# A change to a kernel

A Trainium2 kernel in raw Bass. Each change is traced through the code before it is run; then its result is given, and at the end why.

## The inputs

From the reference program:

~~~python
kernel_name = 'mk_hybrid_d1_jaxref_r8_7b8462'
~~~

The reference program's inputs, by name, type and shape:

~~~text
L0_attn_a_x: float32 [2, 1024, 128]
L0_attn_a_Wq: float32 [128, 1024]
L0_attn_a_Wkv: float32 [128, 128]
L0_attn_a_Wout: float32 [1024, 128]
L0_attn_a_bout: float32 [128]
L0_attn_a_rel_emb: float32 [32, 16]
L0_attn_b_qkv_w: float32 [128, 384]
L0_attn_b_qkv_b: float32 [384]
L0_attn_b_w1_write: float32 [128, 64]
L0_attn_b_w2_write: float32 [128, 64]
L0_attn_b_w1_read: float32 [128, 64]
L0_attn_b_w2_read: float32 [128, 64]
L0_attn_b_kv_geo_w: float32 [128, 256]
L0_attn_b_out_w: float32 [128, 128]
L0_attn_b_out_b: float32 [128]
L0_attn_b_kv_gate: float32 []
L0_attn_b_mem_scale: float32 [16]
L0_attn_b_decay_logits: float32 [16]
L0_ffn_router_w: float32 [128, 8]
L0_ffn_w1: float32 [8, 128, 512]
L0_ffn_b1: float32 [8, 512]
L0_ffn_w2: float32 [8, 512, 128]
L0_ffn_b2: float32 [8, 128]
~~~

## The kernel

This version passes the check below. Parts that the changes do not touch are left out, as marked.

~~~python
import numpy as np
import concourse.bass as bass
from concourse import mybir
from contextlib import ExitStack
F32 = mybir.dt.float32
F32R = mybir.dt.float32r
BF16 = mybir.dt.bfloat16
I32 = mybir.dt.int32
ALU = mybir.AluOpType
ACT = mybir.ActivationFunctionType
AX = mybir.AxisListType
P = 128
BATCH, SEQ, D = 2, 1024, 128
TOK = BATCH * SEQ
TILES = TOK // P
QT = SEQ // P
BANK = 512
BLK = BANK // P
EPS = 1e-5
MASKED = 1e30
A_HEADS, A_DH = 16, 64
BUCKETS, MAX_DIST = 32, 128
BIAS_W = 2 * P
BIAS_M = P + BIAS_W - 1
B_HEADS, B_DH = 16, 8
GRP = 4
# ... lines 27 to 35 left out
        self.eng, self.sem, self.n = eng, sem, 0
# ... lines 37 to 40 left out
class Phase:
# ... lines 42 to 46 left out
    def sem(self, name):
        sem = self.ctx.enter_context(self.nc.semaphore(f"{self.name}_{name}"))
        self.used.append(sem)
        return sem
    def psum(self, name, shape):
        return self.ctx.enter_context(self.nc.psum_tensor(f"{self.name}_{name}", shape, F32))
    def sb(self, name, shape, dt=F32):
        return self.ctx.enter_context(self.nc.sbuf_tensor(f"{self.name}_{name}", shape, dt))
# ... lines 55 to 58 left out
        for sem in self.used:
            self.nc.sync.sem_clear(sem)
        return out
def dispatch(nc, name, X, stats, xn, xnT, ident, router, consts, slot, gate, xe_dram, sent, loads):
    upper, ones_bf, prio, spare_e, spare = consts
    NC = TILES // BLK
    with Phase(nc, name) as ph:
# ... lines 66 to 71 left out
        bank = [ph.psum(f"bank{i}", [P, BANK]) for i in range(NC)]
# ... lines 73 to 83 left out
        def _(pe):
# ... lines 85 to 96 left out
            def counts(c):
# ... lines 98 to 102 left out
                for i in range(c * BLK):
                    nc.tensor.matmul(out[:, 0:BLK, :], ones_bf[:, :], mask_bf[:, i:i + 1, :].to_broadcast([P, BLK, E]), start=False, stop=False)
# ... lines 105 to 117 left out
        def _(act):
            def deviation(k):
                act.wait_ge(var_ready, k + 1)
                rows = slice(parts[k].start, parts[k].stop)
                nc.scalar.activation(dev[:, rows], var[:, rows], ACT.Sqrt).then_inc(dev_ready, 1)
            def copy(c):
                act.wait_ge(turned, c + 1)
                b, at = c // (QT // BLK), 1 + (c % (QT // BLK)) * BANK
                nc.scalar.activation(xnT[:, b, at:at + BANK], bank[c][:, :], ACT.Copy).then_inc(copied, 1)
# ... lines 127 to 134 left out
        def _(dve):
            link = Chain(dve, chain)
            def wide(x):
                return x.unsqueeze(2).to_broadcast([P, BLK, E])
            def variance(k):
# ... lines 140 to 142 left out
                rows = slice(parts[k].start, parts[k].stop)
                nc.vector.tensor_scalar(var[:, rows], mv[:, rows, 1], EPS, None, ALU.add).then_inc(var_ready, 1)
            def inverse(k):
                rows = slice(parts[k].start, parts[k].stop)
                dve.wait_ge(dev_ready, k + 1)
                link(nc.vector.reciprocal(rstd[:, rows], dev[:, rows]))
            def normal(c):
                for i in range(c * BLK, (c + 1) * BLK):
                    nc.vector.tensor_scalar(xn[:, i, 0:D], X[:, i, :], mv[:, i, 0:1], rstd[:, i:i + 1],
                                            ALU.subtract, ALU.mult).then_inc(xn_ready, 1)
            def choose(c):
                dve.wait_ge(routed, c + 1)
                link(nc.vector.tensor_reduce(chunk(m1, c), chunk(logit, c), AX.X, ALU.max))
                nc.vector.tensor_tensor(chunk(rank, c), chunk(logit, c), wide(chunk(m1, c)), ALU.subtract).then_inc(ranked, 1)
                dve.wait_ge(ranked, c + 1)
                link(nc.vector.scalar_tensor_tensor(chunk(best, c), chunk(rank, c), 0.0, chunk(prio, c), ALU.is_equal, ALU.mult))
                link(nc.vector.tensor_reduce(chunk(m2, c), chunk(best, c), AX.X, ALU.max))
                nc.vector.tensor_tensor(chunk(mask_bf, c), chunk(best, c), wide(chunk(m2, c)), ALU.is_equal).then_inc(masked, 1)
                link(nc.vector.tensor_tensor(chunk(mask, c), chunk(best, c), wide(chunk(m2, c)), ALU.is_equal))
            def place(c):
                here = count[c % 2][:, 0:BLK, :]
                dve.wait_ge(counted, c + 1)
                nc.vector.scalar_tensor_tensor(chunk(kept, c), here, float(CAP), chunk(mask, c), ALU.is_le, ALU.mult)
                link(nc.vector.tensor_tensor(chunk(row, c), here, chunk(spare_e, c), ALU.subtract))
                link(nc.vector.tensor_tensor(chunk(row, c), chunk(row, c), chunk(kept, c), ALU.mult))
                link(nc.vector.tensor_reduce(chunk(found, c), chunk(row, c), AX.X, ALU.add))
                nc.vector.scalar_tensor_tensor(chunk(slot, c), chunk(found, c), -1.0, chunk(spare, c), ALU.add, ALU.add).then_inc(placed, 1)
# ... lines 170 to 186 left out
            link(nc.vector.reciprocal(m5[:, :], m4[:, :]))
            nc.vector.tensor_tensor(gate[:, :], m3[:, :], m5[:, :], ALU.mult)
        @block.gpsimd
        def _(pool):
            for i in range(TILES):
                if i % BLK == 0:
                    pool.wait_ge(placed, i // BLK + 1)
                pool.indirect_dma_start(out=xe_dram[:, :], out_offset=bass.IndirectOffsetOnAxis(ap=slot[:, i:i + 1], axis=0),
                                        in_=xn[:, i, :], in_offset=None).then_inc(sent, 16)
def attention_a(nc, name, xnT, wq, KH, KL, Vd, bias_near, woa, X, stats, ident, raw_0, QS_0, bias_loaded, biased, copies, beside):
    HS = 8
    SETS = BATCH * A_HEADS // HS
# ... lines 199 to 205 stand in the diff
        t = g % QT
        return t if g < GROUPS - QT else QT - 2 - t // 2 * 2 + t % 2
    def steps(g):
        return tile(g) + 1
    def place(g):
        n = g // QT
        return n // 2, n % 2
    def is_long(t):
        return steps(t // HS) > BLK
    def first_col(t):
        return 0 if is_long(t) else t // 2 % 2 * BANK
    def used_before(t):
        return t - 2 if is_long(t) or t < 4 or is_long(t - 2) else t - 4
    def near_cols(g):
# ... lines 220 to 226 stand in the diff
        for i in range(steps(g)):
            step_no[g, i] = len(step_no)
        steps_before.append(len(step_no))
    def in_turn(g, j):
        if 0 < g <= GROUPS:
# ... lines 232 to 239 stand in the diff
            yield "q", g + 1
    slot, kinds = {}, []
    for t in TICKS:
        for kind, key in in_turn(*t):
            slot[kind, key] = len(kinds)
            kinds.append((kind, key))
    with Phase(nc, name) as ph:
        score = [ph.psum(f"score{i}", [P, 2 * BANK]) for i in range(2)]
        bank = [ph.psum(f"slot{i}", [P, BANK]) for i in range(SLOTS_S)]
        o_ps = ph.psum("o", [P, BANK])
        QS = [QS_0, [ph.sb(f"QS1{c}", [P, BLK, P], F32R) for c in "ab"]]
# ... lines 251 to 265 stand in the diff
            return prob[g % 2]
        def emptied(u):
            kind, key = kinds[u]
            if kind == "a":
                return moved_a, step_no[key] + 1
            if kind == "b":
# ... lines 272 to 279 stand in the diff
            def open_slot(u):
                if u >= SLOTS_S:
                    pe.wait_ge(*emptied(u - SLOTS_S))
                return bank[u % SLOTS_S]
            def queries(g):
                b, s = place(g)
                dst = open_slot(slot["q", g])
                at = 1 + tile(g) * P
                for jj in range(BLK):
                    w = (s * BLK + jj) * 2 * A_DH
                    ins = nc.tensor.matmul(dst[:, jj * P:(jj + 1) * P], wq[:, w:w + 2 * A_DH], xnT[:, b, at:at + P],
                                           start=True, stop=True)
                ins.then_inc(slot_filled, 1)
            def scores(g, j):
                b, s = place(g)
                qt, t = tile(g), g * HS + j
                at_col = first_col(t)
                if used_before(t) >= 0 and (t >= 4 or is_long(t)):
                    pe.wait_ge(exp_done, used_before(t) + 1)
                if g and j < 2:
                    pe.wait_ge(queries_ready, 2 * (g - 1) + j + 1)
                for c0 in range(0, P * (qt + 1), BANK):
                    w = max(min(BANK, P * (qt + 1) - c0), 2 * P)
                    at = b * SEQ + c0
                    for k, part in enumerate((KH, KL)):
                        ins = nc.tensor.matmul(score[t % 2][:, at_col + c0:at_col + c0 + w], QS[g % 2][j % 2][:, j // 2, :],
                                               part[:, at:at + w], start=k == 0, stop=k == 1)
                    if k == 1 and c0 + BANK < P * (qt + 1):
                        ins.then_inc(first_done, 1)
                ins.then_inc(qk_done, 1)
# ... lines 310 to 316 stand in the diff
            def values(g, i):
                b, s = place(g)
                k = step_no[g, i]
                pe.wait_ge(moved_a, k + 1)
                pe.wait_ge(moved_b, k + 1)
                if i == 0 and g >= 1:
                    pe.wait_ge(scaled, g)
                for half in range(2):
# ... lines 325 to 337 stand in the diff
                pe.wait_ge(scaled, g + 1)
                if g == 0:
                    pe.wait_ge(biased, 1)
                for jj in range(BLK):
                    ins = nc.tensor.matmul(dst[:, 0:P], OT[g % 2][:, jj * P:(jj + 1) * P], woa[:, s * BLK + jj, :],
                                           start=jj == 0, stop=jj == BLK - 1)
                ins.then_inc(slot_filled, 1)
            for g, j in TICKS:
                if g < GROUPS:
                    scores(g, j)
                if j == 0 and g >= 2:
                    for i in range((steps(g - 2) - 1) // RUN * RUN, steps(g - 2)):
                        values(g - 2, i)
                if 0 < g <= GROUPS:
                    for i in steps_at(g - 1, j):
                        turn(g - 1, i, 0)
                        turn(g - 1, i, 1)
# ... lines 355 to 362 stand in the diff
                    queries(g + 1)
        @block.vector
        def _(dve):
            far_no = {t: i for i, t in enumerate(t for t in range(UNITS) if near_cols(t // HS) < P * steps(t // HS))}
            two_no = {t: i for i, t in enumerate(t for t in range(UNITS) if P * steps(t // HS) > BANK)}
            def row_max(g, j):
                b, s = place(g)
                t, nk = g * HS + j, P * steps(g)
                at = first_col(t)
# ... lines 372 to 375 left out
                if t >= HS:
                    dve.wait_ge(exp_done, t - HS + 1)
# ... lines 378 to 380 left out
                    nc.vector.tensor_reduce(least, score[t % 2][:, at:at + nk - win], AX.X, ALU.min).then_inc(far_done, 1)
                    dve.wait_ge(far_done, far_no[t] + 1)
                    dve.wait_ge(qk_done, t + 1)
                near = score[t % 2][:, at + nk - win:at + nk]
                nc.vector.tensor_tensor_reduce(out=near, in0=near, in1=bias_near[:, s * HS + j, BANK - win:], scale=1.0, scalar=least,
                                               op0=ALU.add, op1=ALU.min, accum_out=m_all[:, j:j + 1]).then_inc(max_done, 1)
            def move(g, i):
                k, u = step_no[g, i], slot["b", (g, i)]
                dve.wait_ge(slot_filled, u + 1)
# ... lines 390 to 406 stand in the diff
                dve.wait_ge(slot_filled, u + 1)
                if s == 0 and tile(g) == 0:
                    dve.wait_ge(biased, b + 1)
                if s:
                    dve.wait_ge(added, g // QT * QT - QT + tile(g) + 1)
                x = X[:, b * QT + tile(g), :]
                nc.vector.tensor_tensor(x, x, bank[u % SLOTS_S][:, 0:P], ALU.add).then_inc(added, 1)
                if s:
                    dve.wait_ge(added, g + 1)
                    nc.vector.bn_stats(stats[:, b * QT + tile(g), :], x)
            for g, j in TICKS:
# ... lines 418 to 429 stand in the diff
        def _(act):
            def copy_queries(g):
                u = slot["q", g]
                act.wait_ge(slot_filled, u + 1)
                if g >= 3:
                    act.wait_ge(queries_ready, 2 * (g - 2))
                nc.scalar.activation(raw[g % 2][:, :], bank[u % SLOTS_S][:, :], ACT.Copy, scale=scale).then_inc(copied, 1)
            def high_queries(g, half):
                own = OWN[half]
                act.wait_ge(copied, g)
                if g >= 2:
                    act.wait_ge(qk_done, (g - 1) * HS)
                nc.scalar.activation(QS[g % 2][half].rearrange("p j q -> p (j q)")[own, :], raw[g % 2][own, :], ACT.Copy).then_inc(high_done, 1)
            def exp(t):
                g, j = t // HS, t % HS
                nk, at = P * steps(g), first_col(t)
# ... lines 446 to 452 stand in the diff
                k, u = step_no[g, i], slot["a", (g, i)]
                act.wait_ge(slot_filled, u + 1)
# ... lines 455 to 466 stand in the diff
                    exp(t - 1)
# ... lines 468 to 475 stand in the diff
                    if g + 1 < GROUPS and j == QAT + 1 + half:
                        high_queries(g + 1, half)
# ... lines 478 to 510 stand in the diff
    HALF = BANK // P
    S_STEPS = tuple((qt, c) for qt in range(QT) for c in range(1 + qt // HALF))
    T_STEPS = tuple((c, kt) for c in range(SEQ // BANK) for kt in range((c + 1) * HALF))
    PER = len(S_STEPS)
    GROUPS = BATCH * NG
    STEPS = GROUPS * PER
    LAG = 10
    VW = V9.shape[-1]
    RING, SLOTS_S = 4, 3
# ... lines 520 to 547 left out
    slot, opened = {}, 0
    for n in range(-LAG, STEPS + 3):
        if n + LAG < STEPS:
            for a in range(GRP):
                slot["s", n + LAG, a] = opened
                opened += a % 2 or not is_small(n + LAG)
        for kind, k in (("max", turns_max(n)), ("out", turns_out(n))):
            if k is not None:
                slot[kind, k] = opened
                opened += 1
    with Phase(nc, name) as ph:
        st = ph.psum("st", [P, GRP, BANK])
        bank = [ph.psum(f"slot{i}", [P, BANK]) for i in range(SLOTS_S)]
        pv = ph.psum("pv", [P, BANK])
        probT = [ph.sb(f"probT{i}", [P, GRP, BANK]) for i in range(2)]
        OT = [ph.sb(f"OT{i}", [P, BANK]) for i in range(2)]
        shift = [ph.sb(f"shift{i}", [P, SEQ], F32R) for i in range(2)]
        least = [ph.sb(f"least{i}", [P, 2, GRP, QT]) for i in range(2)]
        both = ph.sb("both", [P, GRP, HALF])
        rinv = [ph.sb(f"rinv{i}", [P, HALF, GRP]) for i in range(2)]
        alone = [ph.sb(f"alone{i}", [P, GRP, P], F32R) for i in range(RING)]
        q_alone = ph.sem("q_alone")
        slot_filled, slot_free = ph.sem("slot_filled"), ph.sem("slot_free")
        joined, high, max_ready = ph.sem("joined"), ph.sem("high"), ph.sem("max_ready")
        shift_ready = ph.sem("shift_ready")
        st_done, exp_done, masked = ph.sem("st_done"), ph.sem("exp_done"), ph.sem("masked")
        pv_done, out_ready, inverted = ph.sem("pv_done"), ph.sem("out_ready"), ph.sem("inverted")
# ... lines 575 to 580 left out
        def place(m):
            G = m // PER
            return G // NG, G % NG
        @block.tensor
        def _(pe):
            def open_slot(u):
                if u >= SLOTS_S:
                    pe.wait_ge(slot_free, u - SLOTS_S + 1)
                return bank[u % SLOTS_S]
            def scores(m, a):
# ... lines 591 to 596 left out
                s = bank[slot["s", m, a] % SLOTS_S] if second else open_slot(slot["s", m, a])
                at, to = b * SEQ + c * BANK, second * (BANK // 2)
                wide = max(w, 2 * P)
                ins = nc.tensor.matmul(s[:, to:to + wide], alone[j % RING][:, a, :], KS4[:, g, at:at + wide], start=True, stop=True)
                if second or not is_small(m):
                    ins.then_inc(slot_filled, 1)
            def scores_t(n, pair):
                b, g = place(n)
                c, kt, lo = t_part(n)
                if n >= 1:
                    pe.wait_ge(exp_done, 2 * (n - 1) + pair + 1)
# ... lines 608 to 623 left out
            def values(n):
# ... lines 625 to 628 left out
                else:
                    pe.wait_ge(exp_done, 2 * n + 2)
# ... lines 631 to 636 left out
            def turn(u, blocks):
                dst = open_slot(u)
                for j in range(HALF):
                    ins = nc.tensor.transpose(dst[:, j * P:(j + 1) * P], blocks[:, j, :], ident[:, :])
                ins.then_inc(slot_filled, 1)
# ... lines 642 to 667 left out
        def _(dve):
            def row_least(m, a):
                qt, c, w = s_part(m)
                u = slot["s", m, a]
                dve.wait_ge(slot_filled, u + 1)
# ... lines 673 to 682 left out
            def finish_max(m):
                half = half_of(m)
                G = m // PER
                h = halves_before[m]
                dve.wait_ge(slot_free, slot["s", m, GRP - 1] + 1)
# ... lines 688 to 693 left out
                dst = cols[G % 2][:, half * HALF:(half + 1) * HALF, :].rearrange("p q (a r) -> p q a r", a=GRP)
                nc.vector.tensor_scalar(dst[:, :, :, 0].bitcast(F32R), found, -1.0, None, ALU.mult).then_inc(high, 1)
                dve.wait_ge(high, h + 1)
                nc.vector.scalar_tensor_tensor(dst[:, :, :, 1], found, -1.0, dst[:, :, :, 0], ALU.mult, ALU.subtract).then_inc(max_ready, 1)
            def place_shift(k):
                u, half = slot["max", k], half_of(k)
                dve.wait_ge(slot_filled, u + 1)
                if k // PER >= 2:
                    dve.wait_ge(st_done, 2 * ((k // PER - 2) * PER + (HALF if half == 0 else PER)))
# ... lines 703 to 706 left out
            def normalize(k):
# ... lines 708 to 710 left out
                dve.wait_ge(slot_filled, u + 1)
                got = bank[u % SLOTS_S][:, :].rearrange("p (j a r) -> p j a r", j=HALF, a=GRP)
                r = rinv[i % 2]
                nc.vector.reciprocal(r[:, :, :], got[:, :, :, B_DH]).then_inc(inverted, 1)
                dve.wait_ge(inverted, i + 1)
                at = b * QT + c * HALF
                dst = O_all[:, at:at + HALF, g * GRP * B_DH:(g + 1) * GRP * B_DH].rearrange("p j (a d) -> p j a d", a=GRP)
                nc.vector.tensor_tensor(dst, got[:, :, :, 0:B_DH], r[:, :, :].unsqueeze(3).to_broadcast([P, HALF, GRP, B_DH]),
                                        ALU.mult).then_inc(slot_free, 1)
# ... lines 720 to 731 left out
        def _(act):
            def exp(n, pair):
                c, kt, lo = t_part(n)
                act.wait_ge(st_done, 2 * n + pair + 1)
                if n >= 2:
                    act.wait_ge(pv_done, n - 1)
                two = slice(2 * pair, 2 * pair + 2)
                nc.scalar.activation(probT[n % 2][:, two, lo:], st[:, two, lo:], ACT.Exp, scale=-1.0).then_inc(exp_done, 1)
            for n in range(0, STEPS + 1):
# ... lines 741 to 743 left out
                if n >= 1 and ends_chunk(n - 1):
                    i = chunks_before[n - 1]
                    act.wait_ge(pv_done, n)
                    if i >= 2:
                        act.wait_ge(slot_filled, slot["out", chunk_ends[i - 2]] + 1)
                    nc.scalar.activation(OT[i % 2][:, :], pv[:, :], ACT.Copy).then_inc(out_ready, 1)
        @block.gpsimd
        def _(pool):
            def query_alone(j):
                b, g = j // QT // NG, j // QT % NG
                at = b * SEQ + j % QT * P
                if j >= RING:
                    last = max(m for m in range((j - RING) // QT * PER, ((j - RING) // QT + 1) * PER) if tile_of(m) == j - RING)
                    pool.wait_ge(slot_filled, slot["s", last, GRP - 1] + 1)
                nc.gpsimd.tensor_tensor(alone[j % RING][:, :, :], QS4[:, g, at:at + P].bitcast(F32).unsqueeze(1).to_broadcast([P, GRP, P]),
                                        hmask.unsqueeze(2).to_broadcast([P, GRP, P]), ALU.mult).then_inc(q_alone, 1)
            made = 0
            for n in range(-LAG, STEPS):
# ... lines 762 to 767 left out
                if n >= 0 and on_diagonal(n):
                    c, kt, lo = t_part(n)
                    for pair in range(2):
                        pool.wait_ge(exp_done, 2 * n + pair + 1)
# ... lines 772 to 774 left out
def project_out(nc, name, O_all, w_out, X, stats, ident):
    with Phase(nc, name) as ph:
        NC = TILES // BLK
# ... lines 778 to 800 left out
        def _(act):
            for c in range(NC):
                act.wait_ge(turned, c + 1)
                nc.scalar.activation(oT[c][:, :], pt[c][:, :], ACT.Copy).then_inc(moved, 1)
# ... lines 805 to 813 left out
def opening(nc, t, X, xn, xnT, tab, col, wkv, rel, g_sb, by_dist_dram, bias_near, upper_bf, ones_bf, KH, KL, Vd, wqa, raw, QS,
            wq_loaded, expand, expanded, load_bias):
    NC = TILES // BLK
    ident = col["ident"]
    lo, hi = COLS["bucket"]
    with Phase(nc, "open") as ph:
# ... lines 820 to 822 left out
        bank = [ph.psum(f"bank{i}", [P, BANK]) for i in range(2)]
# ... lines 824 to 833 left out
        OWN = [slice(0, A_DH), slice(A_DH, P)]
# ... lines 835 to 838 left out
        def _(sp):
# ... lines 840 to 842 left out
            sp.dma_start(ident, t["table"][:, 0:P]).then_inc(ident_loaded, 16)
# ... lines 844 to 857 left out
        def _(pool):
            nc.gpsimd.memset(bias_near[:, :, 0:BANK - BIAS_W], 0.0).then_inc(q_low, 1)
            for half in range(2):
                pool.wait_ge(q_low, half + 1)
                pool.wait_ge(q_high, half + 1)
                q, own, other = QS[half].rearrange("p j q -> p (j q)"), OWN[half], OWN[1 - half]
                nc.gpsimd.tensor_tensor(q[other, :], raw[own, :], q[own, :].bitcast(F32), ALU.subtract).then_inc(q_low, 1)
# ... lines 865 to 912 left out
        def _(act):
# ... lines 914 to 916 left out
            def copy(c):
                act.wait_ge(turned, c + 1)
                b, at = c // 2, 1 + (c % 2) * BANK
                nc.scalar.activation(xnT[:, b, at:at + BANK], bank[c % 2][:, :], ACT.Copy).then_inc(copied, 1)
            def move_keys(c):
                act.wait_ge(k_done, c + 1)
                nc.scalar.activation(KH[:, c * BANK:(c + 1) * BANK], kp[c % 2][:, :], ACT.Copy).then_inc(high, 1)
            def copy_queries():
                act.wait_ge(q_done, 1)
                nc.scalar.activation(raw[:, :], q_ps[:, :], ACT.Copy, scale=-(A_DH ** -0.5)).then_inc(q_copied, 1)
            def high_queries(half):
                own = OWN[half]
                act.wait_ge(q_copied, 1)
                nc.scalar.activation(QS[half].rearrange("p j q -> p (j q)")[own, :], raw[own, :], ACT.Copy).then_inc(q_high, 1)
# ... lines 931 to 944 left out
        def _(dve):
# ... lines 946 to 958 left out
            def normal(c):
                for i in range(c * BLK, (c + 1) * BLK):
                    nc.vector.tensor_scalar(xn[:, i, 0:D], X[:, i, :], mv[:, i, 0:1], rstd[:, i:i + 1],
                                            ALU.subtract, ALU.mult).then_inc(xn_ready, 1)
            def low_keys(c):
                part = slice(c * BANK, (c + 1) * BANK)
                dve.wait_ge(high, c + 1)
                nc.vector.tensor_tensor(KL[:, part], kp[c % 2][:, :], KH[:, part].bitcast(F32), ALU.subtract).then_inc(low, 1)
# ... lines 967 to 991 left out
def experts(nc, name, X, gate, b1T, w1, w2, b2, weights, sent, xe_dram, ye_dram, ident, out):
    with Phase(nc, name) as ph:
        RING = 2
# ... lines 995 to 1074 left out
        def _(act):
            def copy(e):
# ... lines 1077 to 1079 left out
                nc.scalar.activation(xeT[e % RING][:, :], t_ps[e % RING][:, :], ACT.Copy).then_inc(xeT_ready, 1)
# ... lines 1081 to 1096 left out
        def _(dve):
# ... lines 1098 to 1106 left out
            for e in range(E):
# ... lines 1108 to 1112 left out
                nc.vector.tensor_tensor(ye[e % RING][:, :, :], y_ps[e % RING][:, :, :],
                                        b2[:, e, :].unsqueeze(1).to_broadcast([P, 2, D]), ALU.add).then_inc(ye_ready, 1)
# ... lines 1115 to 1121 left out
def geometry(nc, X, stats, xn, xnT, w_geo, sel, decay_logits, scale_row, kv_gate, gate, ident, constants, w_q, q_bias, q_scale, QS4,
             w_kv, k_bias, v_bias, wob, boutb, q_rest, KS4, room):
    H = B_HEADS
    WT = 2 * QT
    NB = 6
    with Phase(nc, "geo") as ph:
        G_W, T_W = BATCH * 2 * QT * 8 * H, WT * 6 * H
        shared = ph.sb("shared", [P, G_W + 2 * T_W])
        G = shared[:, 0:G_W].rearrange("p (b f w t a c h) -> p b f w t a c h", b=BATCH, f=2, w=2, t=QT // 2, a=2, c=4)
# ... lines 1131 to 1135 left out
        L = L_room[:, :].rearrange("p (b n c h) -> p b n c h", b=BATCH, n=WT, c=6)
# ... lines 1137 to 1143 left out
        bank = [ph.psum(f"bank{i}", [P, BANK]) for i in range(NB)]
# ... lines 1145 to 1149 left out
        summed, inverted, scaled_read = ph.sem("summed"), ph.sem("inverted"), ph.sem("scaled_read")
# ... lines 1151 to 1157 left out
        NC = TILES // BLK
        zeroed, shifted, q_done, q_ready = ph.sem("zeroed"), ph.sem("shifted"), ph.sem("q_done"), ph.sem("q_ready")
        NG, NK = H // GRP, 3
        geo = [L_room[:, i * 2 * D:(i + 1) * 2 * D].rearrange("p (w h d) -> p w h d", w=2, h=H) for i in range(NK)]
        key = [L_room[:, (2 * NK + i) * D:(2 * NK + i + 1) * D].rearrange("p (h d) -> p h d", h=H) for i in range(NK)]
# ... lines 1163 to 1168 left out
        high_done, rep_done, k_done, k_moved = (ph.sem(n) for n in ("high_done", "rep_done", "k_done", "k_moved"))
        widened, rested = ph.sem("widened"), ph.sem("rested")
        def copies(i, r):
            return rep[i % NK][:, :, :, r:r + REP // 2, :].rearrange("p g a r d -> p (g a) r d")
# ... lines 1173 to 1180 left out
        def _(pool):
# ... lines 1182 to 1192 left out
            def read_scale(b):
                pool.wait_ge(inverted, b + 1)
                n2 = inv[:, b, 1, :, :]
                nc.gpsimd.tensor_tensor(n2, n2, scale_row[:, :].unsqueeze(1).to_broadcast([P, QT, H]), ALU.mult).then_inc(scaled_read, 1)
            constants()
            nc.gpsimd.tensor_copy(v_wide[:, :], v_bias[:, 0:1].to_broadcast([P, P])).then_inc(widened, 1)
# ... lines 1199 to 1201 left out
            for k in range(QK):
# ... lines 1203 to 1205 left out
                dst = QS4[:, g, t * BANK:(t + 1) * BANK]
                pool.wait_ge(q_ready, 2 * k + 2)
                nc.gpsimd.tensor_tensor(dst, dst.bitcast(F32), q_rest[:, g, t * BANK:(t + 1) * BANK], ALU.add).then_inc(rested, 1)
# ... lines 1209 to 1213 left out
        def _(pe):
# ... lines 1215 to 1256 left out
            def key_value(i):
# ... lines 1258 to 1262 left out
                nc.tensor.matmul(bank[i % NK][:, :], xnT[:, b, at:at + P], w_kv[:, :], start=True, stop=True).then_inc(kv_done, 1)
            def value_bias():
                pe.wait_ge(widened, 1)
                pe.wait_ge(kv_read, TILES - NK + 1)
                nc.tensor.matmul(bank[TILES % NK][:, 0:D], v_wide[:, :], wob, start=True, stop=True).then_inc(kv_done, 1)
# ... lines 1268 to 1315 left out
        def _(act):
# ... lines 1317 to 1320 left out
            def copy(c):
                act.wait_ge(x_turned, c + 1)
                b, at = c // 2, 1 + (c % 2) * BANK
                nc.scalar.activation(xnT[:, b, at:at + BANK], turns[c % 2], ACT.Copy).then_inc(copied, 1)
            def moved(u):
                act.wait_ge(g_done, u + 1)
                b, f, t = u // 4, u // 2 % 2, 2 * (u % 2)
                dst = G[:, b, f, :, t:t + 2, :, :, :].rearrange("p w t a c h -> p t w (a c h)")
                src = bank[u % NB][:, :].rearrange("p (t w k) -> p t w k", t=2, w=2)
                nc.scalar.activation(dst, src, ACT.Copy).then_inc(g_moved, 1)
# ... lines 1331 to 1352 left out
            def move_scores(b):
                act.wait_ge(scored, 3 * b + 3)
                rows = slice(64 * b, 64 * b + 64)
                nc.scalar.activation(turned_s[rows, :], acc[rows, :], ACT.Copy).then_inc(s_moved, 1)
# ... lines 1357 to 1384 left out
            for i in range(TILES + 2):
                if i < TILES:
# ... lines 1387 to 1389 left out
                    nc.scalar.activation(copies(i, 0).bitcast(F32R), key_copies(i), ACT.Copy).then_inc(high_done, 1)
                if i == 2:
                    act.wait_ge(rested, QK)
                if i >= 2:
                    act.wait_ge(k_done, i - 1)
                    nc.scalar.activation(KS4[:, :, (i - 2) * P:(i - 1) * P], k_ps[(i - 2) % NK][:, :].rearrange("p (g t) -> p g t", g=NG),
                                         ACT.Copy).then_inc(k_moved, 1)
        @block.vector
        def _(dve):
# ... lines 1399 to 1413 left out
            def normal(c):
                for i in range(c * BLK, (c + 1) * BLK):
                    nc.vector.tensor_scalar(xn[:, i, 0:D], X[:, i, :], mv[:, i, 0:1], rstd[:, i:i + 1],
                                            ALU.subtract, ALU.mult).then_inc(xn_ready, 1)
            def cross(b, halves):
# ... lines 1419 to 1427 left out
                dst = L[:, b, :, :, :].rearrange("p (w f t) c h -> p f w (t c h)", w=2, f=2)[:, halves]
                first, second = (x[:, n, :, :].rearrange("p (f w t) c h -> p f w (t c h)", w=2, t=QT // 2) for x in (T1, T2))
                nc.vector.tensor_tensor(dst, first, second, ALU.subtract).then_inc(lines, halves.stop - halves.start)
# ... lines 1431 to 1438 left out
            def write_products(b):
                line, scaled, out = L[:, b, 0:QT, :, :], T2[:, 0:QT, :, :], prod[0][:, b * QT:(b + 1) * QT, :, :]
# ... lines 1441 to 1466 left out
            def scan(b, g):
                j = b * 3 + g
                n, m = 4 * j, M[j % 2]
                for c in range(2):
                    dve.wait_ge(turned, n + c + 1)
                    nc.vector.tensor_tensor_scan(m[:, 1 + c * BANK:1 + (c + 1) * BANK], decay_b, bank[(n + c) % NB][0:ROWS, :],
                                                 0.0 if c == 0 else m[:, c * BANK:c * BANK + 1],
                                                 ALU.mult, ALU.add).then_inc(used, 1)
# ... lines 1475 to 1477 left out
                for c in range(2):
                    dve.wait_ge(turned, n + c + 3)
                    nc.vector.scalar_tensor_tensor(RM[j % 3][:, c * BANK:(c + 1) * BANK], bank[(n + 2 + c) % NB][0:ROWS, :],
                                                   row_decay[0:ROWS, 0:1], m[:, c * BANK:(c + 1) * BANK], ALU.mult, ALU.mult).then_inc(used, 1)
            def read_inverse(b):
                n2 = inv[:, b, 1, :, :]
                dve.wait_ge(summed, 4 * b + 4)
                nc.vector.reciprocal(n2, n2).then_inc(inverted, 1)
            def weigh(b):
                dve.wait_ge(scaled_read, b + 1)
                dve.wait_ge(flipped, b + 1)
                nc.vector.tensor_tensor(z[:, b * QT:(b + 1) * QT, :].rearrange("p (c j) h -> p c j h", c=2),
                                        flip[:, b, :, :].rearrange("p j (c k) -> p c j k", c=2)[:, :, :, 0:H],
                                        inv[:, b, 1, :, :].rearrange("p (c j) h -> p c j h", c=2), ALU.mult).then_inc(nz, 1)
# ... lines 1492 to 1497 left out
            def gated_geo(i):
                dve.wait_ge(kv_done, i + 1)
                nc.vector.tensor_tensor(geo[i % NK][:, :, :, :], kv_ps[i % NK][:, 2:4, :, :],
                                        gate[:, i, :].unsqueeze(1).unsqueeze(3).to_broadcast([P, 2, H, B_DH]), ALU.mult).then_inc(gated, 1)
# ... lines 1502 to 1505 left out
            def add_geo(i):
# ... lines 1507 to 1509 left out
                nc.vector.tensor_tensor(key[i % NK][:, :, :], key[i % NK][:, :, :], geo[i % NK][:, 0, :, :], ALU.add).then_inc(keyed, 1)
# ... lines 1511 to 1567 left out
COLS, at = {}, 0
for key, width in (("ident", P), ("upper", P), ("ones", P), ("window", P), ("prio", TILES * E), ("spare_e", TILES * E),
                   ("spare", TILES), ("sel", 3 * 32), ("hmask", GRP), ("qscale", 2), ("bucket", BIAS_M)):
# ... lines 1571 to 1573 left out
def tables():
# ... lines 1575 to 1598 left out
    for m in range(BIAS_M):
# ... lines 1600 to 1603 left out
        half = BUCKETS // 2
# ... lines 1605 to 1611 left out
def build(nc, t, out):
    ctx = ExitStack()
    with ctx:
        def sb(name, shape, dt=F32):
            return ctx.enter_context(nc.sbuf_tensor(name, shape, dt))
# ... lines 1617 to 1621 left out
        ident = col["ident"]
# ... lines 1623 to 1631 left out
        slot, gate = sb("slot", [P, TILES], I32), sb("gate", [P, TILES])
# ... lines 1633 to 1643 left out
        ph = attn.enter_context(Phase(nc, "setup"))
# ... lines 1645 to 1692 left out
        def copies(pool, what, b=None):
            if what == "clear":
                nc.gpsimd.memset(xn[:, :, 0:D], 0.0).then_inc(cleared, 1)
                pool.wait_ge(cleared, 1)
            elif what == "bias":
                pool.wait_ge(out_loaded, 32)
                mine = X[:, b * QT:(b + 1) * QT, :]
                nc.gpsimd.tensor_tensor(mine, mine, bouta[:, :].unsqueeze(1).to_broadcast([P, QT, D]), ALU.add).then_inc(biased, 1)
                pool.wait_ge(biased, b + 1)
            elif what == "weights":
                pool.wait_ge(late, 16 * LATE)
                nc.gpsimd.tensor_copy(w_kv[:, 0:2 * D], qkvw[:, D:]).then_inc(cleared, 1)
                nc.gpsimd.tensor_copy(w_kv[:, 2 * D:], geow[:, :]).then_inc(cleared, 1)
                nc.gpsimd.tensor_copy(w_q[:, :, :].rearrange("p g (a r d) -> p (g a) r d", a=GRP, r=REP),
                                      qkvw[:, 0:D].rearrange("p (h d) -> p h d", h=B_HEADS).unsqueeze(2).to_broadcast([P, B_HEADS, REP, B_DH])
                                      ).then_inc(cleared, 1)
                pool.wait_ge(cleared, 4)
            else:
                w_lines = geow[:, :].rearrange("p (w a c h) -> p w a c h", w=2, a=2, c=4)
                for i in range(4):
                    nc.gpsimd.tensor_copy(w_lines[:, i % 2, i // 2, :, :].rearrange("p c h -> p h c"),
                                          w_geo[:, i, :].rearrange("p (h c) -> p h c", c=4)).then_inc(cleared, 1)
                pool.wait_ge(cleared, 8)
        raw_0 = attn.enter_context(nc.sbuf_tensor("raw_0", [P, BANK], F32))
        QS_0 = [attn.enter_context(nc.sbuf_tensor(f"QS_0{c}", [P, BLK, P], F32R)) for c in "ab"]
# ... lines 1718 to 1738 left out
        with ExitStack() as a:
# ... lines 1740 to 1742 left out
            cols = [a.enter_context(nc.sbuf_tensor(f"cols{i}", [P, QT, P], F32)) for i in range(2)]
            QS4 = a.enter_context(nc.sbuf_tensor("QS4", [P, B_HEADS // GRP, TOK], F32R))
# ... lines 1745 to 1769 left out
def kernel(**inputs):
# ... lines 1771 to 1774 left out
    for name, a in list(inputs.items()) + [("table", tables())]:
        a = np.ascontiguousarray(a).reshape(np.shape(a) or (1,))
        key = f"in_{name}_dram"
# ... lines 1778 to 1786 left out
~~~

## The check

Each version is built for the chip and then run in the instruction-level simulator with its race detector on. The run must end, and the outputs must be finite and agree with the reference within bounds. A version can fail by a data race, a semaphore race, a deadlock, NaN or inf, wrong values, a read of memory that it has not written, or a refusal by the build. The simulator fills memory that was never written with NaN and refuses most reads of bytes that still belong to an earlier tile. The race detector takes semaphore waits and drains, with what follows from them, as order. Queue order serves between TensorE's matmuls and transposes, except in the row-tile case below; on another engine it does not order a compute instruction's write after an earlier compute instruction's read, whatever the distance. It also counts as data races, when nothing orders them, two engines on one PSUM bank and 32-partition quadrant, reads included; two matmuls from different row tiles of one tiling mode into one bank and quadrant; and two Pool instructions in which different Q7 cores both read or both write the same 16 partitions, the cores being counted from each operand's start partition. A wait on an engine's compute instruction covers its earlier compute instructions. Most reads of SBUF or PSUM bytes last written under another tensor's name are refused, padding included.

## Change 1, to the kernel above

~~~diff
--- before.py
+++ after.py
@@ -199,7 +199,7 @@
     GROUPS = SETS * QT
     UNITS = GROUPS * HS
     RING, SLOTS_S, RUN = 4, 3, 3
-    QAT, RAT, YAT = 2, 5, 3
+    QAT, YAT = 2, 3
     scale = -(A_DH ** -0.5)
     OWN = [slice(0, A_DH), slice(A_DH, P)]
     def tile(g):
@@ -220,7 +220,7 @@
         n = P * steps(g)
         return n - BANK if n - BANK >= BIAS_W else min(n, BIAS_W)
     def steps_at(g, j):
-        return [i for i in range(steps(g)) if 1 + i * (HS - 1) // steps(g) == j]
+        return [i for i in range(steps(g)) if 2 + i * (HS - 2) // steps(g) == j]
     TICKS = [(g, j) for g in range(GROUPS + 1) for j in range(HS)] + [(GROUPS + 1, j) for j in range(4)]
     step_no, steps_before = {}, [0]
     for g in range(GROUPS):
@@ -232,8 +232,6 @@
             for i in steps_at(g - 1, j):
                 yield "a", (g - 1, i)
                 yield "b", (g - 1, i)
-            if j == RAT:
-                yield "r", g - 1
         if 2 <= g and j == YAT:
             yield "y", g - 2
         if g + 1 < GROUPS and j == QAT:
@@ -251,15 +249,13 @@
         raw = [raw_0, ph.sb("raw1", [P, BANK])]
         prob = [ph.sb(f"prob{i}", [P, HS, SEQ - P * (1 - i)]) for i in range(2)]
         pts = [[ph.sb(f"pts{c}{i}", [P, BANK]) for i in range(RING)] for c in "ab"]
-        R = [ph.sb(f"R{i}", [P, BANK]) for i in range(2)]
         OT = [ph.sb(f"OT{i}", [P, BANK]) for i in range(2)]
-        wide = [ph.sb(f"wide{i}", [P, BANK]) for i in range(2)]
         m_far, m_all = ph.sb("m_far", [P, HS]), ph.sb("m_all", [P, HS])
         rowsum, rinv = [ph.sb(f"rowsum{i}", [P, HS]) for i in range(2)], [ph.sb(f"rinv{i}", [P, HS]) for i in range(2)]
         first_done, qk_done, far_done, max_done, exp_done = (ph.sem(n) for n in ("first_done", "qk_done", "far_done", "max_done", "exp_done"))
         slot_filled, moved_a, moved_b = ph.sem("slot_filled"), ph.sem("moved_a"), ph.sem("moved_b")
         copied, high_done, queries_ready = ph.sem("copied"), ph.sem("high_done"), ph.sem("queries_ready")
-        inverted, widened, spread = (ph.sem(n) for n in ("inverted", "widened", "spread"))
+        inverted, weighed = ph.sem("inverted"), ph.sem("weighed")
         summed, scaled, added = (ph.sem(n) for n in ("summed", "scaled", "added"))
         block = ph.block()
         def probs(g):
@@ -272,8 +268,6 @@
                 return moved_b, step_no[key] + 1
             if kind == "q":
                 return copied, key
-            if kind == "r":
-                return spread, key + 1
             return added, key + 1
         @block.tensor
         def _(pe):
@@ -310,7 +304,7 @@
             def turn(g, i, half):
                 dst = open_slot(slot["ab"[half], (g, i)])
                 if i == 0:
-                    pe.wait_ge(exp_done, (g + 1) * HS)
+                    pe.wait_ge(weighed, (g + 1) * HS)
                 for jj in range(BLK):
                     ins = nc.tensor.transpose(dst[:, jj * P:(jj + 1) * P], probs(g)[:, 2 * jj + half, i * P:(i + 1) * P], ident[:, :])
                 ins.then_inc(slot_filled, 1)
@@ -325,13 +319,6 @@
                     ins = nc.tensor.matmul(o_ps[OWN[half], :], Vd[:, b * QT + i, OWN[half]], pts[half][k % RING][:, :],
                                            start=i == 0, stop=i == steps(g) - 1, tile_position=(0, half * A_DH))
                 ins.then_inc(summed, 1)
-            def spread_inverse(g):
-                dst = open_slot(slot["r", g])
-                pe.wait_ge(widened, g + 1)
-                for jj in range(BLK):
-                    ins = nc.tensor.transpose(dst[:, jj * P:(jj + 1) * P],
-                                              wide[g % 2][:, jj * P:(jj + 1) * P], ident[:, :])
-                ins.then_inc(slot_filled, 1)
             def project(g):
                 b, s = place(g)
                 dst = open_slot(slot["y", g])
@@ -355,8 +342,6 @@
                         if i > 0 and i % RUN == 0:
                             for k in range(i - RUN, i):
                                 values(g - 1, k)
-                    if j == RAT:
-                        spread_inverse(g - 1)
                 if g >= 2 and j == YAT:
                     project(g - 2)
                 if g + 1 < GROUPS and j == QAT:
@@ -390,17 +375,17 @@
                 if k >= RING:
                     dve.wait_ge(summed, k - RING + 1)
                 nc.vector.tensor_copy(pts[1][k % RING][:, :], bank[u % SLOTS_S][:, :]).then_inc(moved_b, 1)
-            def invert(g):
-                dve.wait_ge(exp_done, (g + 1) * HS)
+            def invert(g, pair):
+                two = slice(2 * pair, 2 * pair + 2)
+                dve.wait_ge(exp_done, g * HS + 2 * pair + 2)
                 if g >= 2:
-                    dve.wait_ge(widened, g - 1)
-                nc.vector.reciprocal(rinv[g % 2][:, :], rowsum[g % 2][:, :]).then_inc(inverted, 1)
-            def scale_sums(g):
+                    dve.wait_ge(weighed, (g - 2) * HS + 2 * pair + 2)
+                nc.vector.reciprocal(rinv[g % 2][:, two], rowsum[g % 2][:, two]).then_inc(inverted, 1)
+            def keep_sums(g):
                 dve.wait_ge(summed, steps_before[g + 1])
-                dve.wait_ge(spread, g + 1)
                 if g >= 2:
                     dve.wait_ge(slot_filled, slot["y", g - 2] + 1)
-                nc.vector.tensor_tensor(OT[g % 2][:, :], o_ps[:, :], R[g % 2][:, :], ALU.mult).then_inc(scaled, 1)
+                nc.vector.tensor_copy(OT[g % 2][:, :], o_ps[:, :]).then_inc(scaled, 1)
             def add(g):
                 b, s = place(g)
                 u = slot["y", g]
@@ -418,12 +403,12 @@
                 if g < GROUPS:
                     row_max(g, j)
                 if j == 0 and g >= 2:
-                    scale_sums(g - 2)
+                    keep_sums(g - 2)
                 if 0 < g <= GROUPS:
                     for i in steps_at(g - 1, j):
                         move(g - 1, i)
-                    if j == 1:
-                        invert(g - 1)
+                if j % 2 == 0 and 0 < g * HS + j <= UNITS:
+                    invert((g * HS + j - 2) // HS, (j - 2) % HS // 2)
                 if g >= 2 and j == YAT:
                     add(g - 2)
         @block.scalar
@@ -446,7 +431,6 @@
                 act.wait_ge(max_done, t + 1)
                 if j == 0 and g >= 2:
                     act.wait_ge(slot_filled, slot["b", (g - 2, steps(g - 2) - 1)] + 1)
-                    act.wait_ge(inverted, g - 1)
                 nc.scalar.activation(probs(g)[:, j, 0:nk], score[t % 2][:, at:at + nk], ACT.Exp, bias=m_all[:, j:j + 1], scale=-1.0,
                                      accum_out=rowsum[g % 2][:, j:j + 1]).then_inc(exp_done, 1)
             def move(g, i):
@@ -455,12 +439,6 @@
                 if k >= RING:
                     act.wait_ge(summed, k - RING + 1)
                 nc.scalar.activation(pts[0][k % RING][:, :], bank[u % SLOTS_S][:, :], ACT.Copy).then_inc(moved_a, 1)
-            def spread_rows(g):
-                u = slot["r", g]
-                act.wait_ge(slot_filled, u + 1)
-                if g >= 2:
-                    act.wait_ge(scaled, g - 1)
-                nc.scalar.activation(R[g % 2][:, :], bank[u % SLOTS_S][:, :], ACT.Copy).then_inc(spread, 1)
             for g, j in TICKS:
                 t = g * HS + j
                 if 0 < t <= UNITS:
@@ -468,8 +446,6 @@
                 if 0 < g <= GROUPS:
                     for i in steps_at(g - 1, j):
                         move(g - 1, i)
-                    if j == RAT:
-                        spread_rows(g - 1)
                 if g + 1 < GROUPS and j == QAT:
                     copy_queries(g + 1)
                 for half in range(2):
@@ -478,33 +454,32 @@
         beside(block)
         @block.gpsimd
         def _(pool):
-            def split_queries(g):
-                for half in range(2):
-                    pool.wait_ge(high_done, 2 * (g - 1) + half + 1)
-                    q, own, other = QS[g % 2][half].rearrange("p j q -> p (j q)"), OWN[half], OWN[1 - half]
-                    if g - 1 + half:
-                        pool.wait_ge(queries_ready, 2 * (g - 1) + half)
-                    nc.gpsimd.tensor_tensor(q[other, :], raw[g % 2][own, :], q[own, :].bitcast(F32), ALU.subtract).then_inc(queries_ready, 1)
-                pool.wait_ge(queries_ready, 2 * g)
-            def widen(g):
-                pool.wait_ge(inverted, g + 1)
-                if g >= 2:
-                    pool.wait_ge(slot_filled, slot["r", g - 2] + 1)
-                nc.gpsimd.tensor_copy(wide[g % 2][:, :].rearrange("p (h d) -> p h d", h=HS),
-                                      rinv[g % 2][:, :].unsqueeze(2).to_broadcast([P, HS, A_DH])).then_inc(widened, 1)
+            def split_queries(g, half):
+                pool.wait_ge(high_done, 2 * (g - 1) + half + 1)
+                q, own, other = QS[g % 2][half].rearrange("p j q -> p (j q)"), OWN[half], OWN[1 - half]
+                if g - 1 + half:
+                    pool.wait_ge(queries_ready, 2 * (g - 1) + half)
+                nc.gpsimd.tensor_tensor(q[other, :], raw[g % 2][own, :], q[own, :].bitcast(F32), ALU.subtract).then_inc(queries_ready, 1)
+            def weigh(g, j):
+                pool.wait_ge(inverted, (g * HS + j) // 2 + 1)
+                p = probs(g)[:, j, 0:P * steps(g)]
+                nc.gpsimd.tensor_scalar(p, p, rinv[g % 2][:, j:j + 1], None, ALU.mult).then_inc(weighed, 1)
             copies(pool, "clear")
-            split_queries(1)
-            copies(pool, "bias", 0)
             for g in range(GROUPS):
-                widen(g)
-                if g + 2 < GROUPS:
-                    pool.wait_ge(widened, g + 1)
-                    split_queries(g + 2)
+                for j in range(HS):
+                    weigh(g, j)
+                    if g + 1 < GROUPS and j in (3, 5):
+                        pool.wait_ge(weighed, g * HS + j + 1)
+                        split_queries(g + 1, j // 2 - 1)
+                        pool.wait_ge(queries_ready, 2 * g + j // 2)
+                pool.wait_ge(weighed, (g + 1) * HS)
                 if g == 0:
+                    copies(pool, "bias", 0)
+                if g == 2:
                     copies(pool, "weights")
-                if g == 2:
+                if g == 5:
                     copies(pool, "bias", 1)
-                if g == 3:
+                if g == 6:
                     copies(pool, "lines")
 def attention_b(nc, name, QS4, KS4, V9, O_all, ident, hmask, ones_r, later, cols, bias_out):
     NG = B_HEADS // GRP
~~~

### Trace

1. The hunks, in order.
   - `RAT` goes. `steps_at` becomes `2 + i * (HS - 2) // steps(g)`, and the `"r"` slot kind goes from `in_turn` and `emptied`.
   - The buffers `R` and `wide` go. The semaphores `widened` and `spread` go, and `weighed` comes.
   - PE: `turn` waits `weighed` instead of `exp_done`; `spread_inverse` goes.
   - DVE: `invert` works by pairs of columns; `scale_sums` becomes `keep_sums`, a plain copy of `o_ps` to `OT`.
   - ACT: `exp` loses its wait on `inverted`; `spread_rows` goes.
   - Pool: `widen` goes. `weigh` multiplies `probs(g)` in place by `rinv`, `split_queries` runs by halves inside the group, and the `copies` calls move later.

2. Constants. SETS = 2*16/8 = 4, so GROUPS = 32 and UNITS = 256. With 1 step, `steps_at` gives j = 2. With 8 steps, i = 0..7 give 2, 2, 3, 4, 5, 5, 6, 7. Every i falls in j 2..7, so no turn is lost.

3. Slot numbering. Is the order of `in_turn` still the order in which PE opens slots? The generator yields a,b per step, then y at j = 3, then q at j = 2. PE issues turns, then `project`, then `queries`. DVE runs `move` before `add`, and ACT runs `move` before `copy_queries`. The orders agree without "r".

4. `invert` indices. Tick t = 2 gives (0, pair 0). Tick (g,0) gives ((8g-2)//8, 6//2) = (g-1, 3). Tick (32,0), t = 256, passes `<= UNITS` and gives (31, 3). The nth invert belongs to units 2n-2 and 2n-1, so `inverted >= (g * HS + j) // 2 + 1` in `weigh` names exactly the pair of unit (g,j). For (1,5) this is 13//2+1 = 7, and the seventh invert is t = 14, group 1, pair 2. That pair is columns 4 and 5, which is right.

5. Reads of `weigh`. Is `probs(g)[:, j, 0:P*steps(g)]` written first? `exp` writes `0:nk` with nk = P*steps(g). Pool waits on `inverted`, and DVE's reciprocal came after `exp_done >= g*HS + 2*pair + 2`, which covers both units. Width and order agree. The operands are fp32 in SBUF with a [P,1] fp32 scalar and no PSUM, so the Pool restriction in the Trainium skill's PSUM page is not touched.

6. The lost ACT wait `inverted, g - 1`. May `exp(g,j)` now overwrite `rowsum[g % 2]` before `invert(g-2)` has read it? At j = 0 ACT still waits `slot_filled` for `("b", (g-2, last))`. PE filled that slot after `turn(g-2, 0)` waited `weighed >= (g-1)*8`. The last `weigh` of g-2 followed `inverted` for pair 3, and DVE completion covers pairs 0..2. That chain orders the reads of `rowsum`, Pool's in-place write of `prob` and PE's read of it before the new `exp`. Later j follow that same ACT wait.

7. `rinv` reuse. `invert(g, pair)` writes columns read by `weigh(g-2, 2*pair)` and the next one. The wait is `weighed >= (g-2)*HS + 2*pair + 2`. For g = 2, pair 0 that is 2, meaning units (0,0) and (0,1) are done. Exact.

8. PE reading weighed data. `turn(g,0,0)` waits `weighed >= (g+1)*HS`, and later steps follow it on PE. `weighed` has one incrementer, Pool, once per unit, so no foreign increment can meet a wait.

9. Removed waits around `o_ps` and `OT`. `keep_sums(g)` waits `summed >= steps_before[g+1]`, so all `values(g)` are complete. `values(g+1, 0)` waits `scaled >= g+1`, so the bank is read before it is rewritten. `OT[g % 2]` waits for `slot["y", g-2]` filled, after `project(g-2)` read it. `spread` guarded only `R`, which no longer exists.

10. Could the split queries deadlock?
   - Pool in group 0 runs weigh 0..3, then `split_queries(1,0)`, waiting `high_done >= 1`. ACT gives that at tick (0,3), after `copy_queries(1)` at (0,2), fed by PE `queries(1)` at (0,2).
   - weigh(0,3) needs the invert at (0,4), which needs only exp(3).
   - weigh(0,5) needs (0,6); then `split_queries(1,1)` follows. PE `scores(1,0)` wants `queries_ready >= 1`, met from ticks of group 0.
   - weigh(0,7) needs the DVE invert at (1,0), behind `row_max(1,0)`, which needs `scores(1,0)`. That split already lies earlier in Pool's order, so there is no cycle.

11. A middle trip, g = 9. PE at (9,2) blocks on `weighed >= 72`, the end of group 8. Pool's group 8 needs `high_done` up to 18, from ACT ticks (8,3) and (8,4), and the invert at DVE tick (9,0), behind `row_max(9,0)`. None of these needs PE past (9,1). DVE's `move` at (9,2) comes after the invert at (9,0). Its invert at (9,2) waits `exp_done` 74, and ACT runs exp(73) first in that tick. It proceeds.

12. Slots and ring at a full tick. After an 8-step group, tick 2 opens a0, b0, a1, b1, q with three slots. b1 reuses a0's bank, released by ACT's move of step 0 in the same tick. The previous group's remaining `values` ran at j = 0, so the `summed` condition for the first four moves is met. `values` of steps 0..2 follow turn 3, before step 4's move needs step 0. The tail holds too: `keep_sums(31)` and `add(31)` at (33,0) and (33,3).

13. Pool cores. `split_queries` reads `raw[own]` and writes `q[other]` with starts at partitions 0 and 64, while `weigh` starts at 0, so cores can meet on the same partitions. The Trainium skill's GPSIMD page states that consecutive Pool instructions are no barrier between cores. Before the split stands `pool.wait_ge(weighed, g * HS + j + 1)`, and after it `pool.wait_ge(queries_ready, 2 * g + j // 2)`: 2g+1 for j = 3 and 2g+2 for j = 5, matching half 0 and 1. Both sides are fenced. `pool.wait_ge(weighed, (g + 1) * HS)` precedes the `copies`, which end in waits of their own.

14. `raw` and `QS` reuse. `copy_queries(g)` for g >= 3 waits `queries_ready >= 2*(g-2)`, both halves of group g-2. `high_queries` waits `qk_done >= (g-1)*HS`, after the last scores on that `QS`. The half-by-half split keeps these counts.

15. Moved copies. "bias" 0 now follows group 0; `project(0)` and `add(0)`, at tick (2,3), wait `biased >= 1`. "bias" 1 follows group 5; `add(16)` waits `biased >= 2` at (18,3). "weights" stays before "lines", so the `cleared` targets 4 and 8 keep their order. What `beside` waits for is left out; nothing printed in attention waits on `cleared`.

16. Arithmetic. Dividing each probability row by its sum before the value product equals scaling the sums afterwards, up to fp32 rounding. SBUF use falls by `R` and `wide`.

17. Weighing. No suspicion stayed open. The riskiest new access is Pool's in-place write of `probs(g)` between ACT's `exp` and PE's transposes, with the buffer reused two groups later. `pe.wait_ge(weighed, (g + 1) * HS)` together with ACT's `slot_filled` wait closes it. A hidden dependency in `beside` is the residual risk. A pass is expected.

Verdict before the run: it passes the check (chance of passing: 88 in 100).

### Result

The version passed the check. It also gave the right result on a Trainium2 chip.

## Why change 1 passed

A near version failed with a data race:

~~~text
RaceCondition: Serialization hazard (Pool instruction with Q7 core 4 writing SBUF partitions 64-79 then Pool instruction with Q7 core 0 writing SBUF partitions 64-79): the earlier instruction is Pool instruction #14 and engine Pool is only synchronized with Pool instructions through #9 when the current instruction issues; two Q7 cores both reading, or both writing, the same 16 SBUF partitions at the same time can corrupt data and hang the Pool engine (seen on trn2 hardware). Make the Pool engine wait for the earlier instruction's completion before it issues the current one.
Earlier instruction:
[cut]
~~~

From that version to this one:

~~~diff
--- before.py
+++ after.py
@@ -470,5 +470,8 @@
                     weigh(g, j)
                     if g + 1 < GROUPS and j in (3, 5):
+                        pool.wait_ge(weighed, g * HS + j + 1)
                         split_queries(g + 1, j // 2 - 1)
+                        pool.wait_ge(queries_ready, 2 * g + j // 2)
+                pool.wait_ge(weighed, (g + 1) * HS)
                 if g == 0:
                     copies(pool, "bias", 0)
~~~

The riskiest place is the Pool stream, where `split_queries` now sits between `weigh` calls. `weigh` works on all partitions from start 0, so core 4 writes partitions 64-79. In `split_queries` with half 0, `other` is `slice(A_DH, P)`. The output `q[other, :]` therefore starts at partition 64, and core 0 writes 64-79. With half 1, the operand `raw[g % 2][own, :]` starts at 64 and is read, so read pairs can meet as well.

Queue order does not separate the cores: the skill's GPSIMD page says consecutive Pool instructions are no barrier. The check's rule counts two cores both reading or both writing the same 16 partitions as a race.

`pool.wait_ge(weighed, g * HS + j + 1)` completes every earlier `weigh` before the split. `pool.wait_ge(queries_ready, 2 * g + j // 2)` completes the split before the next `weigh`: 2g+1 at j = 3, 2g+2 at j = 5.

The near version lacks both. Its message has core 4, then core 0, writing 64-79, with Pool synchronized only through #9 when #14 is the earlier instruction. The likely pair is `weigh(0, 3)` and `split_queries(1, 0)`; the part of the message that is printed names neither. `pool.wait_ge(weighed, (g + 1) * HS)` is also missing there, but that run reports nothing about it.

The trace in hindsight. One sentence of step 9 is too narrow: `spread` guarded not only `R` but also, through `emptied`, the bank slot of kind "r"; both are gone, so nothing hangs on it. Step 13 decided it: it saw that starts 0 and 64 put different cores on the same partitions and quoted both fences, which are the lines the near version lacks. Recounted, 2 * g + j // 2 gives 2g+1 and 2g+2, and the split's own increments reach exactly those values.

Step 17 ranked the in-place write of `probs(g)` as the riskiest access. That chain is closed as stated, but the near run shows the Pool core overlap as the place where a missing line fails.

Step 15 left open what `beside` waits for, in lines not printed. The pass settles that doubt for the simulator, and the stated right result on the chip agrees.

To carry over. When a Pool instruction on operands starting at partition 64 is interleaved with Pool instructions starting at 0, check that Pool waits for completion on both sides of it, since queue order does not keep different Q7 cores off the same 16 partitions.
